# A change to a kernel

A Trainium2 kernel in raw Bass. Each change is traced through the code before it is run; then its result is given, and at the end why.

## The inputs

The reference program's inputs, by name, type and shape:

~~~text
x: float32 [16, 224, 512]
ctx_768: float32 [16, 750, 384]
L0_xattn_Wq: float32 [512, 512]
L0_xattn_bq: float32 [512]
L0_xattn_Wk: float32 [512, 384]
L0_xattn_bk: float32 [512]
L0_xattn_Wv: float32 [512, 384]
L0_xattn_bv: float32 [512]
L0_xattn_Wo: float32 [512, 512]
L0_xattn_bo: float32 [512]
L0_ffn_w1: float32 [8, 512, 256]
L0_ffn_b1: float32 [8, 256]
L0_ffn_w2: float32 [8, 256, 512]
L0_ffn_b2: float32 [8, 512]
L0_ffn_centroids: float32 [8, 512]
L0_ffn_w_route: float32 [8, 512]
~~~

## The kernel

This version passes the check below. Parts that the changes do not touch are left out, as marked.

~~~python
from contextlib import ExitStack
import concourse.bass as bass
from concourse import mybir
F32 = mybir.dt.float32
F32R = mybir.dt.float32r
ALU = mybir.AluOpType
ACT = mybir.ActivationFunctionType
AX = mybir.AxisListType
P = 128
B, NQ, D = 16, 224, 512
NKV, C = 750, 384
H, HD = 16, 32
SCALE = 1.0 / float(HD) ** 0.5
EPS = 1e-5
DC, CC = D // P, C // P
QT, QP = 2, NQ // 2
# ... lines 17 to 21 left out
KHALF = ((0, 376), (376, 374))
# ... lines 23 to 26 left out
RSQRT_STEPS = 12
SCRATCH = {}
def rsqrt(dve, done, before, src, eps, guard, v, y, tmp, first=0, last=RSQRT_STEPS):
    steps = [lambda: dve.tensor_scalar(v, src, eps, None, guard),
             lambda: dve.tensor_scalar(y.bitcast(I32), v.bitcast(I32), 1, None, ALU.logical_shift_right),
             lambda: dve.tensor_scalar(y.bitcast(I32), y.bitcast(I32), -1.0, RSQRT_SEED, ALU.mult, ALU.add)]
    for _ in range(3):
        steps += [lambda: dve.tensor_tensor(out=tmp, in0=y, in1=y, op=ALU.mult),
                  lambda: dve.scalar_tensor_tensor(out=tmp, in0=tmp, scalar=-0.5, in1=v, op0=ALU.mult, op1=ALU.mult),
                  lambda: dve.scalar_tensor_tensor(out=y, in0=tmp, scalar=1.5, in1=y, op0=ALU.add, op1=ALU.mult)]
    assert len(steps) == RSQRT_STEPS
    for n in range(first, last):
        if n:
            dve.wait_ge(done, before + n)
        steps[n]().then_inc(done, 1)
    if last == RSQRT_STEPS:
        dve.wait_ge(done, before + last)
# ... lines 44 to 46 left out
        eng.wait_ge(semaphore, n)
GROUPS = B * NG
SB, MB = 2, 3
# ... lines 50 to 56 stand in the diff
NORM_EPS2 = 1e-24
FT = E * DE // P
TB = 512
NB = B * NQ // TB
TILES = (2 * B * NQ + E * (P - 1)) // P
LC = TILES + 1
DUMP = B * NQ
W_PIECES = 2 * E
ACT_EARLY = E + 3
XG, YO = 6, 4
# ... lines 67 to 69 left out
WIDE = D + 4
# ... lines 71 to 95 left out
def expert_phase(nc, x1_d, w1, b1, w2, b2, centroids, w_route, ident_d, gates_dram, out):
    x, ctxT, wqT, bq, wkT, bk, wvT, bv, woT, bo, ident, x1 = SCRATCH["attention"]
    with ExitStack() as es:
        start = -(-nc.sbuf_base // 32) * 32
        es.enter_context(nc.sbuf_tensor("arena", [P, (nc.sbuf_top - start) // 4 - 8], F32))
        def region(at):
            here = [at]
            def take(name, shape, dt=F32):
                offset, size = here[0], 2 if dt == F16 else 4
                for n in shape[1:]:
                    size *= n
                here[0] += -(-size // 32) * 32
                return nc.alloc_sbuf_tensor_at(name, shape, dt, offset=offset)
            return take, here
        def sem(name):
            return es.enter_context(nc.semaphore(name))
        rows = nc.dram_tensor("rows_d", (2 * DUMP + YO, WIDE), F32, kind="Internal").ap()
        sb, here = region(start)
# ... lines 114 to 136 left out
        bo_s = sb("bo_s", [P, D])
        x_res = sb("x_res", [P, QT, D])
        y_T = sb("y_T", [P, DC, NQ])
        o_s = sb("o_s", [P, NQ])
        rw = sb("rw", [P, DC, 2 * E])
        mneg = sb("mneg", [XU, P], F32R)
        here[0] = zone_end = max(here[0], zone_c + 4 * E * D + 2 * (2 * TT * P + TT * LC))
        bq_s, bk_s, bv_s = sb("bq_s", [P, NG]), sb("bk_s", [P, NG]), sb("bv_s", [P, NG])
        id_s = sb("id_s", [P, P])
        lgs = sb("lgs", [P, TT, E])
        ones, own, mx = sb("ones", [P, HD]), sb("own", [P, GH]), sb("mx", [P, XU])
        stats, mv = sb("stats", [P, QT, 6]), sb("mv", [P, QT, 2])
        ve, rstd, rtmp = sb("ve", [P, QT]), sb("rstd", [P, QT]), sb("rtmp", [P, QT])
# ... lines 150 to 155 stand in the diff
        in_a, end_a = region(start)
        w1_h, w1_l = in_a("w1_h", [P, E, DC, DE], F32R), in_a("w1_l", [P, E, DC, DE], F32R)
        b1_hl, ones_r = in_a("b1_hl", [P, E, DE], F32R), in_a("ones_r", [P, P], F32R)
# ... lines 159 to 161 left out
        assert end_a[0] <= last_at
        table_t, table_x = in_a("table_t", [P, LC], I32), in_a("table_x", [P, LC], I32)
        which, which_i = in_a("which", [1, LC]), in_a("which_i", [1, LC], I32)
        count, tiles_f = in_a("count", [P, E], I32), in_a("tiles_f", [P, E])
        ends, bases = in_a("ends", [P, E]), in_a("bases", [P, E])
        need = in_a("need", [1, YO, LC], I32)
        low, high = in_a("low", [P, 2, TT], F16), in_a("high", [P, 2, TT], F16)
        above = in_a("above", [P, LC])
        empty, slot_f, later = in_a("empty", [P, LC]), in_a("slot_f", [P, LC]), in_a("later", [P, LC])
        assert end_a[0] <= zone_b
        in_b, end_b = region(zone_b)
        w2_l, w2_h = in_b("w2_l", [P, E, 2, D], F32R), in_b("w2_h", [P, E, 2, D], F32R)
        after_w2 = end_b[0]
        xg, y_raw = in_b("xg", [P, XG, WIDE]), in_b("y_raw", [P, 2, D])
        hid, hTs = in_b("hid", [P, 2, DE]), in_b("hTs", [P, 2, 2, 2, P], F32R)
        assert end_b[0] <= zone_c
        in_q, end_q = region(q_own_at)
        b1_th, b1_tl = in_q("b1_th", [2 * E, P], F32R), in_q("b1_tl", [2 * E, P], F32R)
        assert end_q[0] <= q_own_at + GH * NQ * 4
        in_t, end_t = region(after_w2)
        zero, gate4 = in_t("zero", [YO, WIDE]), in_t("gate4", [P, TT, 2, 4])
        first_of_at = end_t[0]
        first_of, cand = in_t("first_of", [P, TT, E]), in_t("cand", [P, TT, E])
        most_at = end_t[0]
        most, runner, best, gap = (in_t(name, [P, TT]) for name in ("most", "runner", "best", "gap"))
        picks, behind, all_one = in_t("picks", [P, E, 2, TT], F32R), in_t("behind", [P, P], F32R), in_t("all_one", [P, P], F32R)
        going = in_t("going", [P, E, 2 * TT])
        totals_at = end_t[0]
        run, prod, slot = in_t("run", [P, E, 2 * TT]), in_t("prod", [P, E, 2 * TT]), in_t("slot", [P, E, 2 * TT])
        after_totals = end_t[0]
        spot, spot_i, low_i = in_t("spot", [P, 2, TT]), in_t("spot_i", [P, 2, TT], I32), in_t("low_i", [P, 2, TT], I32)
        row16, tile16 = in_t("row16", [P, P, CHUNK], F16), in_t("tile16", [P, LC, TT], F16)
        hot_tok1 = in_t("hot_tok1", [P, LC, TT], F16)
        assert end_t[0] <= zone_c
        in_e, end_e = region(totals_at)
        hot_eq = in_e("hot_eq", [P, LC, TT], F16)
        assert end_e[0] <= after_totals
        in_p, end_p = region(first_of_at)
        past, landed = in_p("past", [1, LC, E - 1]), in_p("landed", [1, LC])
        assert end_p[0] <= most_at
        in_c, end_c = region(zone_c)
        b2_all = in_c("b2_all", [P, E, D])
        xTs_at = end_c[0]
        xTs = in_c("xTs", [P, 2, 2, DC, P], F32R)
        y_out = in_c("y_out", [P, YO, D])
        assert end_c[0] <= zone_end
        in_h, end_h = region(xTs_at)
        hot_row, hot_tok0 = in_h("hot_row", [P, 2 * CHUNKS, P, CHUNK], F16), in_h("hot_tok0", [P, LC, TT], F16)
        hot_tok = (hot_tok0, hot_tok1)
        assert end_h[0] <= zone_end
        S = es.enter_context(nc.psum_tensor("S", [P, SB, 512], F32))
        X = es.enter_context(nc.psum_tensor("X", [P, 2, 512], F32))
        O = es.enter_context(nc.psum_tensor("O", [P, 512], F32))
# ... lines 215 to 224 left out
        r_in, cent_ss, newton_c, cent_done = sem("r_in"), sem("cent_ss"), sem("newton_c"), sem("cent_done")
        y_stat, y_var, newton2, yn_done = sem("y_stat"), sem("y_var"), sem("newton2"), sem("yn_done")
        lg_copied = sem("lg_copied")
# ... lines 228 to 245 left out
        gate_out, need_done, safe = sem("gate_out"), sem("need_done"), sem("safe")
        ew_in = [sem(f"ew_in{n}") for n in range(W_PIECES)]
        ew_hi, ew_lo = sem("ew_hi"), sem("ew_lo")
        route, gap_exp = sem("route"), sem("gap_exp")
        place, sums_full = sem("place"), sem("sums_full")
        col_done, row_done, hot_used = sem("col_done"), sem("row_done"), sem("hot_used")
        table_step, table_done, which_done = sem("table_step"), sem("table_done"), sem("which_done")
        g_in = [sem(f"g_in{n}") for n in range(XG)]
# ... lines 254 to 257 left out
        added = [sem(f"added{n}") for n in range(YO)]
# ... lines 259 to 265 left out
        rc = y_T[:].rearrange("p c n -> p (c n)")[0:2 * E, 0:D]
# ... lines 267 to 273 left out
        def bank_of(kind, n):
            return M[:, UNITS[kind, n][0], :]
        def wait_full(eng, kind, n):
            bank, count = UNITS[kind, n]
            eng.wait_ge(misc_full[bank], count + 1)
        def wait_free(eng, kind, n):
            bank, count = UNITS[kind, n]
            eng.wait_ge(misc_free[bank], count + 1)
        def freed(kind, n):
            return misc_free[UNITS[kind, n][0]]
        def residual_of(b):
            return x_ln if b == B - 1 else x_res
# ... lines 286 to 292 stand in the diff
            return pe.matmul(out, lhs[1], rhs[0], start=False, stop=last)
        gates_of = rows[0:2 * DUMP, D:WIDE].rearrange("(t p i) d -> i p t d", p=QP, i=2)
        pieces = [(w1[e].rearrange("(c p) n -> p c n", p=P), w1_h[:, e], w1_l[:, e]) for e in range(E)]
        pieces += [(w2[e].rearrange("(c p) n -> p c n", p=P), w2_h[:, e], w2_l[:, e]) for e in range(E)]
        XT, HP, Y = S, X, M[:, 0:2, :]
        def ht(i):
            return M[:, 2, :] if i % 2 else O
        with nc.Block() as block:
            @block.sync
            def _(sp):
                def load_w(n, dst, src):
                    sp.dma_start(dst.rearrange("p (c n) -> p c n", n=D),
# ... lines 305 to 313 left out
                def load_res(b):
# ... lines 315 to 321 left out
                    sp.dma_start(x_res[0:QP, :, :], xv[b]).then_inc(res_in, 16)
                def store_x1(b):
                    for qt in range(QT):
                        wait_free(sp, f"O{qt}", b)
                    sp.dma_start(x1v[b], residual_of(b)[0:QP, :, :]).then_inc(x1_out, 16)
                def store_xn(b):
                    sp.wait_ge(yn_done, QT * (b + 1))
                    for i in range(2):
                        sp.dma_start(xnv[b, i], x_res[0:QP, :, :]).then_inc(xn_out, 16)
# ... lines 331 to 404 left out
                wait_full(sp, "O1", B - 1)
# ... lines 406 to 410 left out
                sp.wait_ge(need_done, 1)
# ... lines 412 to 417 left out
                for n in range(YO):
                    sp.wait_ge(added[n], 16 * (len(range(n, TILES, YO)) + 1))
            @block.gpsimd
            def _(pool):
                def ctx_lo_part(b, c):
# ... lines 423 to 425 left out
                    pool.tensor_tensor(out=ctx_l[:, c, :], in0=ctx_r[:, c, :], in1=ctx_h[:, c, :],
                                       op=ALU.subtract).then_inc(ctx_lo, 1)
                def add_step(g, i):
# ... lines 429 to 434 left out
                    if i == 0:
                        if g >= 2:
                            wait_full(pool, "den", g - 2)
                        pool.tensor_tensor(out=total, in0=tiles[0], in1=tiles[1], op=ALU.add).then_inc(sum_step, 1)
                    else:
                        pool.wait_ge(sum_step, 5 * g + i)
                        pool.tensor_tensor(out=total, in0=total, in1=tiles[half], op=ALU.add).then_inc(sum_step, 1)
# ... lines 442 to 445 left out
                def add_bo(b):
# ... lines 447 to 452 left out
                    for qt in range(QT):
                        x = residual_of(b)[0:QP, qt, :]
                        pool.tensor_tensor(out=x, in0=x, in1=bo_s[0:QP, :], op=ALU.add).then_inc(bo_added, 1)
# ... lines 456 to 476 left out
                def y_rsqrt(b):
# ... lines 478 to 480 left out
                    v, y, tmp, off = ve2[0:QP, :], rstd2[0:QP, :], rtmp2[0:QP, :], shift2[0:QP, :]
# ... lines 482 to 498 left out
                    sq, ln = square[0:QP, :], length[0:QP, :]
# ... lines 500 to 558 left out
                def first(g, b):
# ... lines 560 to 590 left out
                def gather(i):
                    if i >= XG:
                        pool.wait_ge(t_full, i - XG + 1)
                        pool.wait_ge(y_done, i - XG + 1)
                    pool.indirect_dma_start(out=xg[:, i % XG, :], out_offset=None, in_=rows,
                                            in_offset=bass.IndirectOffsetOnAxis(ap=table_x[:, i:i + 1], axis=0)
                                            ).then_inc(g_in[i % XG], 16)
                def add_rows(i):
# ... lines 599 to 601 left out
                    pool.indirect_dma_start(out=out[:, :],
                                            out_offset=bass.IndirectOffsetOnAxis(ap=table_t[:, i:i + 1], axis=0),
                                            in_=y_out[:, i % YO, :], in_offset=None, bounds_check=DUMP - 1,
                                            oob_is_err=False, compute_op=ALU.add).then_inc(added[i % YO], 16)
# ... lines 606 to 621 left out
            def _(act):
                def w_split(dst, raw, scale, n):
                    act.wait_ge(w_in[n], 16)
                    act.activation(dst[:, :, :], raw.rearrange("p (c n) -> p c n", n=D), ACT.Copy,
                                   scale=scale).then_inc(w_hi, 1)
                def ctx_hi_part(b, c):
# ... lines 628 to 631 left out
                    act.activation(ctx_h[:, c, :], ctx_r[:, c, :], ACT.Copy).then_inc(ctx_hi, 1)
# ... lines 633 to 636 left out
                def ln_apply(b):
                    if b >= B:
                        return
                    act.wait_ge(newton, LN_STEPS * (b + 1))
                    for qt in range(QT):
                        act.activation(x_ln[0:QP, qt, :], x_ln[0:QP, qt, :], ACT.Identity, bias=shift[0:QP, qt:qt + 1],
                                       scale=rstd[0:QP, qt:qt + 1]).then_inc(xn_done, 1)
                def xT_part(b, i):
# ... lines 645 to 649 left out
                    act.activation(xT_h[:, 2 * i:2 * i + 2, :],
                                   bank_of(f"xT{i}", b)[:, 0:2 * NQ].rearrange("p (c n) -> p c n", c=2),
                                   ACT.Copy).then_inc(xT_hi, 1)
# ... lines 653 to 661 left out
                def q_apart(g):
# ... lines 663 to 667 left out
                    for j in range(GH):
                        act.activation(q_own[:, g % 2, j, :], qh_s[:, g % 2, :], ACT.Copy,
                                       scale=own[:, j:j + 1]).then_inc(own_done, 1)
                def k_hi(g, i):
                    if g >= GROUPS:
                        return
                    off, w = KHALF[i]
# ... lines 675 to 680 left out
                def v_out(b, kt):
# ... lines 682 to 690 left out
                    act.activation(v23[0:KP, b % 2, kt, :], bank[0:KP, 2 * P:4 * P],
                                   ACT.Copy).then_inc(freed(f"V{kt}", b), 1)
                def max_out(g):
# ... lines 694 to 698 left out
                    act.activation(mneg[:, :], bank_of("mT", g)[0:XU, 0:P], ACT.Copy, scale=-1.0).then_inc(freed("mT", g), 1)
# ... lines 700 to 710 left out
                def o_copy(g):
# ... lines 712 to 716 left out
                    act.activation(o_s[:, :], O[:, 0:NQ], ACT.Copy).then_inc(ocopy_done, 1)
                def o_hi(g):
# ... lines 719 to 721 left out
                    if g >= OS:
                        wait_full(act, "O1", (g - OS) // NG)
                    act.activation(oT_h[:, g % OS, :], o_s[:, :], ACT.Identity,
                                   bias=bv_s[:, g % NG:g % NG + 1]).then_inc(oh_done, 1)
                def y_apply(b):
                    if not 0 <= b < B:
                        return
                    act.wait_ge(newton2, shifted(b))
                    if b < B - 1:
                        act.wait_ge(x1_out, 16 * (b + 1))
# ... lines 732 to 740 stand in the diff
                    if b and i == 0:
                        wait_full(act, "lg1", b - 1)
                    wait_full(act, f"yT{i}", b)
                    act.activation(y_T[:, 2 * i:2 * i + 2, :],
                                   bank_of(f"yT{i}", b)[:, 0:2 * NQ].rearrange("p (c n) -> p c n", c=2),
                                   ACT.Copy).then_inc(freed(f"yT{i}", b), 1)
# ... lines 747 to 752 left out
                act.activation(squares, rc[0:E, :], ACT.Square, accum_out=css[:, :]).then_inc(cent_ss, 1)
                ln_apply(0)
                w_split(wq_h, raw_q, SCALE, 1)
                xT_part(0, 0)
# ... lines 757 to 762 stand in the diff
                act.wait_ge(consts, 4)
                def w_part(n):
                    src, hi, lo = pieces[n]
                    act.wait_ge(ew_in[n], 16)
                    act.activation(hi, lo.bitcast(F32), ACT.Copy).then_inc(ew_hi, 1)
                def after(g):
                    if g == GROUPS - 1:
# ... lines 770 to 782 stand in the diff
                            w_part(n)
                def first(g, b):
# ... lines 785 to 790 stand in the diff
                    exps(g, 2)
                    k_hi(g + 2, 1)
                    exps(g, 3)
# ... lines 794 to 851 left out
                def fourth(g, b):
# ... lines 853 to 863 left out
                    exps(g, 4)
                    exps(g, 5)
# ... lines 866 to 874 stand in the diff
                    exps(g, 11)
                    max_out(g + 1)
                for g in range(-2, GROUPS + LAST):
                    (first, second, third, fourth)[g % NG](g, g // NG)
# ... lines 879 to 881 left out
                def x_high(i):
# ... lines 883 to 885 left out
                    act.activation(xTs[:, 0, i % 2, :, :], XT[:, i % 2, :].rearrange("p (c n) -> p c n", n=P),
                                   ACT.Copy).then_inc(xh_done, 1)
# ... lines 888 to 892 left out
                def h_high(i):
# ... lines 894 to 896 left out
                    act.activation(hTs[:, 0, i % 2, :, :], ht(i)[:, 0:DE].rearrange("p (c n) -> p c n", n=P),
                                   ACT.Copy).then_inc(hh_done, 1)
                def y_scale(i):
                    act.wait_ge(y_read, i + 1)
                    act.wait_ge(added[i % YO], 16 * (i // YO + 1))
                    act.wait_ge(g_in[i % XG], 16 * (i // XG + 1))
                    act.activation(y_out[:, i % YO, :], y_raw[:, i % 2, :], ACT.Identity,
                                   scale=xg[:, i % XG, D:D + 1]).then_inc(y_done, 1)
# ... lines 905 to 917 left out
            def _(dve):
                def w_rest(dst, hi, raw, scale, n):
                    dve.wait_ge(w_hi, n + 1)
                    dve.scalar_tensor_tensor(out=dst[:, :, :], in0=raw.rearrange("p (c n) -> p c n", n=D),
                                             scalar=scale, in1=hi[:, :, :], op0=ALU.mult,
                                             op1=ALU.subtract).then_inc(w_lo, 1)
                def ln_stats(b):
# ... lines 925 to 927 left out
                    if b:
                        dve.wait_ge(newton, LN_STEPS * b)
                    for qt in range(QT):
                        dve.bn_stats(stats[0:QP, qt, :], x_ln[0:QP, qt, :]).then_inc(ln_stat, 1)
                    dve.wait_ge(ln_stat, QT * (b + 1))
# ... lines 933 to 935 left out
                def xT_rest(b, i):
# ... lines 937 to 939 left out
                    dve.tensor_tensor(out=xT_l[:, 2 * i:2 * i + 2, :],
                                      in0=bank_of(f"xT{i}", b)[:, 0:2 * NQ].rearrange("p (c n) -> p c n", c=2),
                                      in1=xT_h[:, 2 * i:2 * i + 2, :], op=ALU.subtract).then_inc(freed(f"xT{i}", b), 1)
                def q_lo(g):
# ... lines 944 to 946 left out
                    dve.scalar_tensor_tensor(out=ql_s[:, g % 2, :], in0=bank_of("Q", g)[:, 0:NQ],
                                             scalar=bq_s[:, g % NG:g % NG + 1], in1=qh_s[:, g % 2, :], op0=ALU.add,
                                             op1=ALU.subtract).then_inc(freed("Q", g), 1)
                def k_lo(g, i):
                    if g >= GROUPS:
                        return
                    off, w = KHALF[i]
                    dve.wait_ge(kh_done, 2 * g + i + 1)
                    dve.scalar_tensor_tensor(out=kl_s[:, g % 2, off:off + w], in0=bank_of(f"K{i}", g)[:, 0:w],
                                             scalar=bk_s[:, g % NG:g % NG + 1], in1=kh_s[:, g % 2, off:off + w],
                                             op0=ALU.add, op1=ALU.subtract).then_inc(freed(f"K{i}", g), 1)
                def maximum(g, u):
# ... lines 959 to 963 left out
                    dve.tensor_reduce(mx[:, u:u + 1], X[:, :, 0:HALF[0][1]], AX.XY, ALU.max).then_inc(max_done, 1)
                def invert(g):
# ... lines 966 to 969 left out
                    dve.reciprocal(den, den).then_inc(inverted, 1)
                def normalise(g):
# ... lines 972 to 975 left out
                    dve.tensor_tensor(out=o_s[:, :], in0=o_s[:, :], in1=bank_of("den", g)[:, 0:NQ],
                                      op=ALU.mult).then_inc(freed("den", g), 1)
                def o_lo(g):
# ... lines 979 to 981 left out
                    dve.scalar_tensor_tensor(out=oT_l[:, g % OS, :], in0=o_s[:, :], scalar=bv_s[:, g % NG:g % NG + 1],
                                             in1=oT_h[:, g % OS, :], op0=ALU.add, op1=ALU.subtract).then_inc(ol_done, 1)
                def residual(b, qt):
                    if not 0 <= b < B:
                        return
                    wait_full(dve, f"O{qt}", b)
                    dve.wait_ge(bo_added, QT * b + qt + 1)
                    x = residual_of(b)[0:QP, qt, :]
# ... lines 990 to 1027 stand in the diff
                    both = bank_of(f"lg{qt}", b)[0:QP, 0:2 * E]
                    kept = lgs[0:QP, QT * b + qt, :]
                    dve.tensor_copy(kept, both[:, E:2 * E]).then_inc(lg_copied, 1)
                    dve.wait_ge(lg_copied, QT * b + qt + 1)
                    dve.scalar_tensor_tensor(out=kept, in0=both[:, 0:E], scalar=length[0:QP, qt:qt + 1], in1=kept,
                                             op0=ALU.mult, op1=ALU.add).then_inc(freed(f"lg{qt}", b), 1)
# ... lines 1034 to 1037 left out
                dve.wait_ge(c_in, 16 * C_LOADS)
                dve.tensor_scalar(bq_s[:, :], bq_s[:, :], SCALE, None, ALU.mult).then_inc(consts, 1)
                dve.tensor_reduce(own[:, :], id_s[:, :].rearrange("p (d j) -> p j d", j=GH), AX.X, ALU.add).then_inc(consts, 1)
# ... lines 1041 to 1046 stand in the diff
                w_rest(wv_l, wv_h, raw_v, 1.0, 2)
                w_rest(wo_l, wo_h, raw_o, 1.0, 3)
                def w_part(n):
                    src, hi, lo = pieces[n]
                    dve.wait_ge(ew_hi, n + 1)
# ... lines 1052 to 1069 stand in the diff
                    maximum(g + 1, 1)
                    maximum(g + 1, 2)
                    k_lo(g + 2, 0)
# ... lines 1073 to 1082 left out
                def second(g, b):
# ... lines 1084 to 1092 left out
                    invert(g - 1)
                    normalise(g - 1)
                    maximum(g + 1, 4)
# ... lines 1096 to 1101 stand in the diff
                    maximum(g + 1, 0)
                    q_lo(g + 2)
                    maximum(g + 1, 1)
# ... lines 1105 to 1135 left out
                lg, cd, ranks = lgs[0:QP, :, :], cand[0:QP, :, :], first_of[0:QP, :, :]
# ... lines 1137 to 1141 left out
                wait_free(dve, "lg1", B - 1)
                dve.tensor_reduce(m1, lg, AX.X, ALU.max).then_inc(route, 1)
                dve.wait_ge(route, 1)
                dve.tensor_tensor(out=cd, in0=lg, in1=over_e(m1), op=ALU.is_equal).then_inc(route, 1)
# ... lines 1146 to 1148 left out
                dve.tensor_reduce(bs, cd, AX.X, ALU.max).then_inc(route, 1)
# ... lines 1150 to 1152 left out
                dve.scalar_tensor_tensor(out=lg, in0=p1.bitcast(F32), scalar=MASKED, in1=lg, op0=ALU.mult,
                                         op1=ALU.add).then_inc(route, 1)
                dve.wait_ge(route, 6)
                dve.tensor_reduce(m2, lg, AX.X, ALU.max).then_inc(route, 1)
                dve.wait_ge(route, 7)
                dve.tensor_tensor(out=gp, in0=m2, in1=m1, op=ALU.subtract).then_inc(route, 1)
                dve.tensor_tensor(out=cd, in0=lg, in1=over_e(m2), op=ALU.is_equal).then_inc(route, 1)
# ... lines 1160 to 1162 left out
                dve.tensor_reduce(bs, cd, AX.X, ALU.max).then_inc(route, 1)
# ... lines 1164 to 1168 left out
                dve.tensor_scalar(g1, gp, 1.0, None, ALU.add).then_inc(route, 1)
                dve.wait_ge(route, 13)
                dve.reciprocal(g1, g1).then_inc(route, 1)
# ... lines 1172 to 1181 left out
                dve.tensor_tensor_scan(runs.rearrange("p e k -> p (e k)"), going[0:QP].rearrange("p e k -> p (e k)"), sums,
                                       0.0, ALU.mult, ALU.add).then_inc(place, 1)
                dve.wait_ge(place, 1)
                dve.tensor_scalar(count[0:QP], runs[:, :, 2 * TT - 1], float(P - 1), None, ALU.add).then_inc(place, 1)
                dve.wait_ge(place, 2)
                dve.tensor_scalar(count[0:QP], count[0:QP], 7, None, ALU.logical_shift_right).then_inc(place, 1)
                dve.wait_ge(place, 3)
                dve.tensor_copy(tiles_f[0:QP], count[0:QP]).then_inc(place, 1)
                dve.wait_ge(place, 4)
                dve.tensor_tensor_scan(ends_q, going[0:QP, 0:E, 1], tiles_f[0:QP], 0.0, ALU.mult, ALU.add).then_inc(place, 1)
                dve.wait_ge(place, 5)
                dve.tensor_tensor(out=bases_q, in0=ends_q, in1=tiles_f[0:QP], op=ALU.subtract).then_inc(place, 1)
                dve.wait_ge(place, 6)
                dve.scalar_tensor_tensor(out=prods, in0=bases_q.unsqueeze(2).broadcast_to([QP, E, 2 * TT]),
                                         scalar=float(P), in1=runs, op0=ALU.mult, op1=ALU.add).then_inc(place, 1)
                dve.wait_ge(place, 7)
                dve.tensor_tensor(out=slots, in0=prods, in1=behinds, op=ALU.subtract).then_inc(place, 1)
# ... lines 1199 to 1202 left out
                dve.tensor_reduce(spot[0:QP].rearrange("p i t -> p (i t)"), by_k(slots), AX.X, ALU.add).then_inc(place, 1)
# ... lines 1204 to 1208 left out
                dve.tensor_scalar(spot_i[0:QP], spot_i[0:QP], 7, None, ALU.logical_shift_right).then_inc(place, 1)
# ... lines 1210 to 1213 left out
                def find_columns(i):
                    if i:
                        dve.wait_ge(col_done, 2 * i)
                    dve.tensor_tensor(out=hot_eq[0:QP], in0=tile16[0:QP],
                                      in1=high[0:QP, i, :].unsqueeze(1).broadcast_to([QP, LC, TT]),
                                      op=ALU.is_equal).then_inc(col_done, 1)
                    dve.wait_ge(col_done, 2 * i + 1)
                    dve.tensor_tensor(out=hot_tok[i][0:QP], in0=hot_eq[0:QP],
                                      in1=token16[0:QP, :].unsqueeze(1).broadcast_to([QP, LC, TT]),
                                      op=ALU.mult).then_inc(col_done, 1)
                def find_rows(i, c):
                    tt, n = slice(CHUNK * c, CHUNK * (c + 1)), CHUNKS * i + c
                    dve.tensor_tensor(out=hot_row[0:QP, n], in0=row16[0:QP],
                                      in1=low[0:QP, i, tt].unsqueeze(1).broadcast_to([QP, P, CHUNK]),
                                      op=ALU.is_equal).then_inc(row_done, 1)
                dve.wait_ge(made, 12)
                dve.wait_ge(xn_out, 32 * B)
                for i in range(2):
                    find_columns(i)
                    for c in range(CHUNKS):
                        find_rows(i, c)
                dve.tensor_tensor(out=past[:, :, :], in0=iota[0:1, 0:LC].unsqueeze(2).broadcast_to([1, LC, E - 1]),
                                  in1=ends[0:1, 0:E - 1].unsqueeze(1).broadcast_to([1, LC, E - 1]),
                                  op=ALU.is_ge).then_inc(place, 1)
                dve.wait_ge(place, 16)
# ... lines 1239 to 1256 stand in the diff
                dve.tensor_scalar(later[:, :], seconds, 0.0, None, ALU.not_equal).then_inc(table_step, 1)
                dve.wait_ge(table_step, 1)
                dve.tensor_tensor(out=slot_f[:, :], in0=seconds, in1=slot_f[:, :], op=ALU.add).then_inc(table_step, 1)
                dve.wait_ge(table_step, 3)
                dve.tensor_scalar(empty[:, :], slot_f[:, :], 0.0, float(DUMP - HALF_TOKENS), ALU.is_equal,
# ... lines 1262 to 1264 left out
                dve.scalar_tensor_tensor(out=slot_f[:, :], in0=slot_f[:, :], scalar=float(HALF_TOKENS), in1=empty[:, :],
                                         op0=ALU.add, op1=ALU.add).then_inc(table_step, 1)
                dve.wait_ge(table_step, 6)
                dve.tensor_tensor(out=slot_f[:, :], in0=slot_f[:, :], in1=above[:, :], op=ALU.subtract).then_inc(table_step, 1)
                dve.wait_ge(table_step, 7)
                dve.tensor_copy(table_t[:, :], slot_f[:, :]).then_inc(table_step, 1)
                dve.scalar_tensor_tensor(out=table_x[:, :], in0=slot_f[:, :], scalar=2.0, in1=later[:, :],
# ... lines 1272 to 1278 stand in the diff
                    dve.tensor_tensor(out=xTs[:, 1, i % 2, :, :], in0=XT[:, i % 2, :].rearrange("p (c n) -> p c n", n=P),
                                      in1=xTs[:, 0, i % 2, :, :], op=ALU.subtract).then_inc(xl_done, 1)
                def h_low(i):
                    dve.wait_ge(hh_done, i + 1)
                    dve.tensor_tensor(out=hTs[:, 1, i % 2, :, :],
                                      in0=ht(i)[:, 0:DE].rearrange("p (c n) -> p c n", n=P),
                                      in1=hTs[:, 0, i % 2, :, :], op=ALU.subtract).then_inc(hl_done, 1)
                def expert_of(i):
                    return dve.value_load(which_i[0:1, i:i + 1], min_val=0, max_val=E - 1)
                def y_bias(i, e):
                    dve.wait_ge(y_full, i + 1)
                    if i >= 2:
                        dve.wait_ge(y_done, i - 1)
                    dve.tensor_tensor(out=y_raw[:, i % 2, :], in0=Y[:, i % 2, :], in1=b2_all[:, e, :],
                                      op=ALU.add).then_inc(y_read, 1)
# ... lines 1294 to 1300 stand in the diff
                    if i + 2 < TILES:
                        x_low(i + 2)
# ... lines 1303 to 1307 left out
            def _(pe):
# ... lines 1309 to 1313 left out
                def transpose_x(b, i):
# ... lines 1315 to 1317 left out
                    pe.wait_ge(xn_done, QT * (b + 1))
                    for c in range(2):
                        for qt in range(QT):
                            o = c * NQ + qt * QP
                            last = pe.transpose(out[:, o:o + QP], x_ln[0:QP, qt, P * (2 * i + c):P * (2 * i + c + 1)],
                                                id_s[0:QP, 0:QP])
                    last.then_inc(full, 1)
                def transpose_y(b, i):
# ... lines 1326 to 1337 stand in the diff
                    if not 0 <= b < B:
                        return
                    out, full = claim(f"lg{qt}", b)
# ... lines 1341 to 1343 left out
                    if qt == 0 and b == 0:
                        wait_free(pe, "rw", 0)
                    for c in range(DC):
                        last = pe.matmul(out[0:QP, 0:2 * E], y_T[:, c, QP * qt:QP * (qt + 1)], rw[:, c, :],
                                         start=c == 0, stop=c == DC - 1)
                    last.then_inc(full, 1)
                def project_k(g, i):
                    if g >= GROUPS:
                        return
                    off, w = KHALF[i]
# ... lines 1354 to 1402 left out
                def transpose_max(g):
# ... lines 1404 to 1407 left out
                    pe.transpose(out[0:XU, 0:P], mx[:, :], id_s[:, :]).then_inc(full, 1)
# ... lines 1409 to 1455 left out
                def project_o(b, qt, part):
                    if not 0 <= b < B:
                        return
                    if part == 0:
                        claim(f"O{qt}", b)
# ... lines 1461 to 1463 left out
                    out, full = M[:, UNITS[f"O{qt}", b][0], :], misc_full[UNITS[f"O{qt}", b][0]]
# ... lines 1465 to 1470 left out
                        last.then_inc(full, 1)
                pe.wait_ge(c_in, 16 * C_LOADS)
# ... lines 1473 to 1479 stand in the diff
                last.then_inc(full, 1)
                pe.wait_ge(w_lo, 1)
                pe.wait_ge(consts, 4)
                pe.wait_ge(cleared, 2)
                def after(g):
                    if g == GROUPS - 1:
                        pe.wait_ge(eb_in, 16)
                        pe.transpose(HP[0:2 * E, 0, 0:P], b1_s[:, :], id_s[:, :]).then_inc(b1_full, 1)
                def first(g, b):
# ... lines 1489 to 1629 left out
                for i in range(2):
                    pe.wait_ge(col_done, 2 * (i + 1))
# ... lines 1632 to 1637 left out
                def fold_x(i):
                    turn = i // XG + 1
                    pe.wait_ge(g_in[i % XG], 16 * turn)
# ... lines 1641 to 1731 left out
~~~

## The check

Each version is built for the chip and then run in the instruction-level simulator with its race detector on. The run must end, and the outputs must be finite and agree with the reference within bounds. A version can fail by a data race, a semaphore race, a deadlock, NaN or inf, wrong values, a read of memory that it has not written, or a refusal by the build. The simulator fills memory that was never written with NaN and refuses most reads of bytes that still belong to an earlier tile. The race detector takes semaphore waits and drains, with what follows from them, as order. Queue order serves between TensorE's matmuls and transposes, except in the row-tile case below; on another engine it does not order a compute instruction's write after an earlier compute instruction's read, whatever the distance. It also counts as data races, when nothing orders them, two engines on one PSUM bank and 32-partition quadrant, reads included; two matmuls from different row tiles of one tiling mode into one bank and quadrant; and two Pool instructions in which different Q7 cores both read or both write the same 16 partitions, the cores being counted from each operand's start partition. A wait on an engine's compute instruction covers its earlier compute instructions. Most reads of SBUF or PSUM bytes last written under another tensor's name are refused, padding included.

## Change 1, to the kernel above

~~~diff
--- before.py
+++ after.py
@@ -50,7 +50,7 @@
 OS = 5
 XU = GH * NQ // P
 LAST = 5
-LN_STEPS, Y_STEPS, LATE_STEPS = 8, 16, 2 * RSQRT_STEPS + 3
+LN_STEPS, Y_STEPS, LATE_STEPS = 8, 16, RSQRT_STEPS + 4
 LATE = B - 1
 E, DE = 8, 256
 TT = B * QT
@@ -150,6 +150,8 @@
         stats2, ve2, rstd2 = sb("stats2", [P, QT, 6]), sb("ve2", [P, QT]), sb("rstd2", [P, QT])
         rtmp2, shift2, mv2 = sb("rtmp2", [P, QT]), sb("shift2", [P, QT]), sb("mv2", [P, QT, 2])
         square, length = sb("square", [P, QT]), sb("length", [P, QT])
+        late_v, late_y, late_t = sb("late_v", [P, 2, QT]), sb("late_y", [P, 2, QT]), sb("late_t", [P, 2, QT])
+        rw_sum, rw_sums, pull = sb("rw_sum", [2 * E, 1]), sb("rw_sums", [P, 2 * E]), sb("pull", [P, 2 * E])
         css, cve, cinv, ctmp = sb("css", [E, 1]), sb("cve", [E, 1]), sb("cinv", [E, 1]), sb("ctmp", [E, 1])
         shift, power, settled = sb("shift", [P, QT]), sb("power", [P, QT]), sb("settled", [P, 1])
         assert here[0] <= nc.sbuf_top
@@ -286,7 +288,7 @@
         def roots(b):
             return Y_STEPS * min(b, LATE) + LATE_STEPS * max(0, b - LATE)
         def shifted(b):
-            return roots(b) + (LN_STEPS if b < LATE else RSQRT_STEPS + 1)
+            return roots(b) + (LN_STEPS if b < LATE else LATE_STEPS)
         def split3(pe, out, lhs, rhs, first, last):
             pe.matmul(out, lhs[0], rhs[0], start=first, stop=False)
             pe.matmul(out, lhs[0], rhs[1], start=False, stop=False)
@@ -732,9 +734,10 @@
                     else:
                         act.wait_ge(xn_out, 32 * b)
                         wait_full(act, "yT1", b - 1)
+                    scales = rstd2[0:QP, :] if b < B - 1 else late_y[0:QP, 0, :]
                     for qt in range(QT):
                         act.activation(x_res[0:QP, qt, :], residual_of(b)[0:QP, qt, :], ACT.Identity, bias=shift2[0:QP, qt:qt + 1],
-                                       scale=rstd2[0:QP, qt:qt + 1]).then_inc(yn_done, 1)
+                                       scale=scales[:, qt:qt + 1]).then_inc(yn_done, 1)
                 def yT_part(b, i):
                     if not 0 <= b < B:
                         return
@@ -757,6 +760,7 @@
                 xT_part(0, 1)
                 w_split(wv_h, raw_v, 1.0, 2)
                 wait_full(act, "rw", 0)
+                act.activation(rw_sums[0:QP, :], bank_of("rw", 0)[0:QP, 2 * E * DC:2 * E * (DC + 1)], ACT.Copy)
                 act.activation(rw[:, :, :], bank_of("rw", 0)[:, 0:2 * E * DC].rearrange("p (c e) -> p c e", e=2 * E),
                                ACT.Copy).then_inc(freed("rw", 0), 1)
                 w_split(wo_h, raw_o, 1.0, 3)
@@ -770,13 +774,16 @@
                         act.wait_ge(b1_full, 1)
                         act.wait_ge(x_full, XU * GROUPS)
                         act.activation(b1_th[:, :], HP[0:2 * E, 0, 0:P], ACT.Copy).then_inc(b1_hi, 1)
+                        yT_part(B - 2, 0)
+                        yT_part(B - 2, 1)
+                        w_part(1)
                     if g == GROUPS:
                         act.wait_ge(kst_in[1], 48 * (GROUPS // 2))
                         act.wait_ge(qst_in[1], 48 * (GROUPS // 2))
                         act.wait_ge(pv_done, 3 * GROUPS)
                         wait_full(act, "den", GROUPS - 1)
                         act.wait_ge(b1_both, 32)
-                        for n in range(ACT_EARLY):
+                        for n in range(4, ACT_EARLY):
                             w_part(n)
                     if g == GROUPS + NG - 1:
                         for n in range(ACT_EARLY, W_PIECES):
@@ -785,6 +792,9 @@
                     q_hi(g + 2)
                     q_apart(g + 2)
                     o_copy(g - 1)
+                    if g == GROUPS:
+                        w_part(2)
+                        w_part(3)
                     exps(g, 0)
                     k_hi(g + 2, 0)
                     exps(g, 1)
@@ -866,9 +876,15 @@
                     v_out(b + 1, 3)
                     exps(g, 6)
                     exps(g, 7)
-                    y_apply(b - 1)
-                    yT_part(b - 1, 0)
-                    yT_part(b - 1, 1)
+                    if b < B:
+                        y_apply(b - 1)
+                    if g == GROUPS - 1:
+                        w_part(0)
+                    else:
+                        yT_part(b - 1, 0)
+                        yT_part(b - 1, 1)
+                    if b == B:
+                        y_apply(b - 1)
                     exps(g, 8)
                     exps(g, 9)
                     exps(g, 10)
@@ -990,38 +1006,58 @@
                     dve.tensor_tensor(out=x, in0=bank_of(f"O{qt}", b)[0:QP, :], in1=x,
                                       op=ALU.add).then_inc(freed(f"O{qt}", b), 1)
                 def late_root(b):
-                    n, m = roots(b), mv2[0:QP, :, :]
-                    v, y, tmp, off = ve2[0:QP, :], rstd2[0:QP, :], rtmp2[0:QP, :], shift2[0:QP, :]
-                    sq, ln = square[0:QP, :], length[0:QP, :]
+                    n, var = roots(b), mv2[0:QP, :, 1]
+                    v, y, tmp = late_v[0:QP], late_y[0:QP], late_t[0:QP]
                     dve.wait_ge(y_var, QT * (b + 1))
                     dve.wait_ge(yn_done, QT * b)
-                    rsqrt(dve, newton2, n, m[:, :, 1], EPS, ALU.add, v, y, tmp)
-                    n += RSQRT_STEPS
-                    dve.scalar_tensor_tensor(out=off, in0=m[:, :, 0], scalar=-1.0, in1=y, op0=ALU.mult,
-                                             op1=ALU.mult).then_inc(newton2, 1)
-                    wait_free(dve, "lg1", b - 1)
-                    dve.tensor_tensor(out=sq, in0=m[:, :, 1], in1=y, op=ALU.mult).then_inc(newton2, 1)
+                    dve.tensor_scalar(v[:, 0, :], var, EPS, None, ALU.add).then_inc(newton2, 1)
+                    dve.wait_ge(newton2, n + 1)
+                    dve.reciprocal(tmp[:, 0, :], v[:, 0, :]).then_inc(newton2, 1)
                     dve.wait_ge(newton2, n + 2)
-                    dve.scalar_tensor_tensor(out=sq, in0=sq, scalar=float(D), in1=y, op0=ALU.mult,
-                                             op1=ALU.mult).then_inc(newton2, 1)
+                    dve.tensor_tensor(out=tmp[:, 0, :], in0=var, in1=tmp[:, 0, :], op=ALU.mult).then_inc(newton2, 1)
                     dve.wait_ge(newton2, n + 3)
-                    rsqrt(dve, newton2, n + 3, sq, NORM_EPS2, ALU.max, v, ln, tmp)
+                    dve.tensor_scalar(v[:, 1, :], tmp[:, 0, :], float(D), NORM_EPS2, ALU.mult, ALU.max).then_inc(newton2, 1)
+                    rsqrt(dve, newton2, n + 3, None, None, None, v, y, tmp, first=1)
+                    dve.scalar_tensor_tensor(out=shift2[0:QP, :], in0=mv2[0:QP, :, 0], scalar=-1.0, in1=y[:, 0, :],
+                                             op0=ALU.mult, op1=ALU.mult).then_inc(newton2, 1)
+                def y_stats_half(b, qt):
+                    if b:
+                        dve.wait_ge(newton2, roots(b))
+                    wait_free(dve, f"O{qt}", b)
+                    dve.bn_stats(stats2[0:QP, qt, :], residual_of(b)[0:QP, qt, :]).then_inc(y_stat, 1)
                 def y_stats(b):
                     if not 0 <= b < B:
                         return
                     if b:
                         dve.wait_ge(newton2, roots(b))
-                    for qt in range(QT):
-                        wait_free(dve, f"O{qt}", b)
-                        dve.bn_stats(stats2[0:QP, qt, :], residual_of(b)[0:QP, qt, :]).then_inc(y_stat, 1)
+                    for qt in range(b == B - 1, QT):
+                        y_stats_half(b, qt)
                     dve.wait_ge(y_stat, QT * (b + 1))
                     dve.tensor_copy(settled[:, :], ones[:, 0:1])
                     for qt in range(QT):
                         dve.bn_aggr(mv2[0:QP, qt, :], stats2[0:QP, qt, :]).then_inc(y_var, 1)
                     if b >= LATE:
                         late_root(b)
+                def last_logits(qt):
+                    wait_full(dve, f"lg{qt}", B - 1)
+                    dve.wait_ge(newton2, roots(B))
+                    n = QT * (B - 1) + 2 * qt
+                    raw, kept = bank_of(f"lg{qt}", B - 1)[0:QP, 0:2 * E], lgs[0:QP, QT * (B - 1) + qt, :]
+                    dve.scalar_tensor_tensor(out=pull[0:QP, :], in0=rw_sums[0:QP, :], scalar=mv2[0:QP, qt, 0:1], in1=raw,
+                                             op0=ALU.mult, op1=ALU.subtract).then_inc(lg_copied, 1)
+                    dve.wait_ge(lg_copied, n + 1)
+                    dve.tensor_scalar(pull[0:QP, :], pull[0:QP, :], late_y[0:QP, 0, qt:qt + 1], -1.0, ALU.mult,
+                                      ALU.mult).then_inc(lg_copied, 1)
+                    dve.wait_ge(lg_copied, n + 2)
+                    dve.scalar_tensor_tensor(out=kept, in0=pull[0:QP, 0:E], scalar=late_y[0:QP, 1, qt:qt + 1],
+                                             in1=pull[0:QP, E:2 * E], op0=ALU.mult, op1=ALU.add
+                                             ).then_inc(freed(f"lg{qt}", B - 1), 1)
+                    wait_free(dve, f"lg{qt}", B - 1)
                 def keep_logits(b, qt):
                     if not 0 <= b < B:
+                        return
+                    if b == B - 1:
+                        last_logits(qt)
                         return
                     wait_full(dve, f"lg{qt}", b)
                     dve.wait_ge(newton2, roots(b + 1))
@@ -1041,6 +1077,8 @@
                 dve.wait_ge(cent_ss, 1)
                 rsqrt(dve, newton_c, 0, css[:, :], NORM_EPS2, ALU.max, cve[:, :], cinv[:, :], ctmp[:, :])
                 dve.tensor_scalar(rc[0:E, :], rc[0:E, :], cinv[:, 0:1], None, ALU.mult).then_inc(cent_done, 1)
+                dve.wait_ge(cent_done, 1)
+                dve.tensor_reduce(rw_sum[:, :], rc[:, :], AX.X, ALU.add).then_inc(cent_done, 1)
                 w_rest(wq_l, wq_h, raw_q, SCALE, 1)
                 xT_rest(0, 0)
                 xT_rest(0, 1)
@@ -1052,18 +1090,17 @@
                     dve.tensor_tensor(out=lo, in0=lo.bitcast(F32), in1=hi, op=ALU.subtract).then_inc(ew_lo, 1)
                 def after(g):
                     if g == GROUPS - 1:
+                        w_part(0)
                         dve.wait_ge(b1_hi, 1)
                         dve.tensor_tensor(out=b1_tl[:, :], in0=HP[0:2 * E, 0, 0:P], in1=b1_th[:, :],
                                           op=ALU.subtract).then_inc(b1_lo, 1)
                     if g == GROUPS:
-                        for n in range(6):
+                        for n in range(1, 4):
                             w_part(n)
                     if g == GROUPS + 2:
                         dve.wait_ge(made, 8)
                         dve.tensor_scalar(behind[:, :], iota[:, :], float(DUMP + 1), lane[:, 0:1], ALU.add,
                                           ALU.is_le).then_inc(masks, 1)
-                        for n in range(6, 10):
-                            w_part(n)
                 def first(g, b):
                     maximum(g + 1, 0)
                     q_lo(g + 2)
@@ -1096,6 +1133,10 @@
                     o_lo(g - 1)
                     maximum(g + 1, 5)
                     residual(b - 1, 0)
+                    if g == GROUPS + 1:
+                        y_stats_half(B - 1, 0)
+                        w_part(4)
+                        w_part(5)
                     maximum(g + 1, 6)
                     residual(b - 1, 1)
                 def third(g, b):
@@ -1239,18 +1280,6 @@
                 dve.tensor_reduce(which[:, :], past[:, :, :], AX.X, ALU.add).then_inc(place, 1)
                 dve.wait_ge(place, 17)
                 dve.tensor_copy(which_i[:, :], which[:, :]).then_inc(which_done, 1)
-                dve.tensor_tensor(out=past[:, :, :], in0=past[:, :, :],
-                                  in1=tiles_f[0:1, 0:E - 1].unsqueeze(1).broadcast_to([1, LC, E - 1]),
-                                  op=ALU.mult).then_inc(place, 1)
-                dve.wait_ge(place, 18)
-                dve.tensor_reduce(landed[:, :], past[:, :, :], AX.X, ALU.add).then_inc(place, 1)
-                dve.wait_ge(place, 19)
-                for n in range(YO):
-                    dve.tensor_scalar(need[:, n, :], landed[:, :], float(YO - 1 - n), None, ALU.add).then_inc(place, 1)
-                dve.wait_ge(place, 19 + YO)
-                dve.tensor_scalar(need[:, :, :], need[:, :, :], 2, None, ALU.logical_shift_right).then_inc(place, 1)
-                dve.wait_ge(place, 20 + YO)
-                dve.tensor_scalar(need[:, :, :], need[:, :, :], 16.0, 16.0, ALU.mult, ALU.add).then_inc(need_done, 1)
                 dve.wait_ge(hot_used, 2 * CHUNKS)
                 firsts, seconds = ht(0)[:, 0:LC], ht(1)[:, 0:LC]
                 dve.tensor_copy(slot_f[:, :], firsts).then_inc(table_step, 1)
@@ -1272,7 +1301,19 @@
                                          op0=ALU.mult, op1=ALU.add).then_inc(table_step, 1)
                 dve.wait_ge(table_step, 9)
                 dve.tensor_copy(settled[:, :], ones[:, 0:1]).then_inc(table_done, 1)
-                for n in range(10, W_PIECES):
+                dve.tensor_tensor(out=past[:, :, :], in0=past[:, :, :],
+                                  in1=tiles_f[0:1, 0:E - 1].unsqueeze(1).broadcast_to([1, LC, E - 1]),
+                                  op=ALU.mult).then_inc(place, 1)
+                dve.wait_ge(place, 18)
+                dve.tensor_reduce(landed[:, :], past[:, :, :], AX.X, ALU.add).then_inc(place, 1)
+                dve.wait_ge(place, 19)
+                for n in range(YO):
+                    dve.tensor_scalar(need[:, n, :], landed[:, :], float(YO - 1 - n), None, ALU.add).then_inc(place, 1)
+                dve.wait_ge(place, 19 + YO)
+                dve.tensor_scalar(need[:, :, :], need[:, :, :], 2, None, ALU.logical_shift_right).then_inc(place, 1)
+                dve.wait_ge(place, 20 + YO)
+                dve.tensor_scalar(need[:, :, :], need[:, :, :], 16.0, 16.0, ALU.mult, ALU.add).then_inc(need_done, 1)
+                for n in range(6, 11):
                     w_part(n)
                 def x_low(i):
                     dve.wait_ge(xh_done, i + 1)
@@ -1294,7 +1335,10 @@
                 dve.wait_ge(which_done, 1)
                 x_low(0)
                 e = expert_of(0)
+                w_part(11)
                 x_low(1)
+                for n in range(12, W_PIECES):
+                    w_part(n)
                 h_low(0)
                 dve.wait_ge(b2_in, 16)
                 for i in range(TILES):
@@ -1326,12 +1370,18 @@
                     if not 0 <= b < B:
                         return
                     out, full = claim(f"yT{i}", b)
-                    pe.wait_ge(yn_done, QT * (b + 1))
+                    source = x_res
+                    if b == B - 1:
+                        source = residual_of(b)
+                        wait_free(pe, "O0", b)
+                        wait_free(pe, "O1", b)
+                    else:
+                        pe.wait_ge(yn_done, QT * (b + 1))
                     for c in range(2):
                         for qt in range(QT):
                             o = c * NQ + qt * QP
                             last = pe.transpose(out[:, o:o + QP],
-                                                x_res[0:QP, qt, P * (2 * i + c):P * (2 * i + c + 1)],
+                                                source[0:QP, qt, P * (2 * i + c):P * (2 * i + c + 1)],
                                                 id_s[0:QP, 0:QP])
                     last.then_inc(full, 1)
                 def logits(b, qt):
@@ -1473,7 +1523,9 @@
                 transpose_x(0, 0)
                 transpose_x(0, 1)
                 out, full = claim("rw", 0)
-                pe.wait_ge(cent_done, 1)
+                pe.wait_ge(cent_done, 2)
+                pe.matmul(out[0:QP, 2 * E * DC:2 * E * (DC + 1)], rw_sum[:, :].broadcast_to([2 * E, QP]), id_s[0:2 * E, 0:2 * E],
+                          start=True, stop=True)
                 for c in range(DC):
                     last = pe.transpose(out[:, 2 * E * c:2 * E * (c + 1)], rc[:, P * c:P * (c + 1)],
                                         id_s[0:2 * E, 0:2 * E])
~~~

### Trace

1. Hunks, in order.
   - `LATE_STEPS` becomes `RSQRT_STEPS + 4` = 16, and `shifted` follows it.
   - Six new SBUF tensors: `late_v/y/t`, `rw_sum`, `rw_sums`, `pull`.
   - ACT `y_apply` scales by `late_y` for b = 15.
   - ACT copies `rw_sums` from columns 64..79 of the `rw` bank.
   - ACT `w_part` 0..3 move before `after(64)`; `yT_part(14)` moves to `after(63)`; the last `yT_part` goes ahead of the last `y_apply`.
   - DVE gets a new `late_root`, `y_stats_half` and `last_logits`; `rw_sum` is reduced; the `w_part` calls are redistributed.
   - The `past`/`landed`/`need` block moves behind `table_done`.
   - PE `transpose_y(15)` reads `x_ln`; a new matmul goes into the `rw` bank.

2. Does the `newton2` count close? roots(15) = 240. The add, reciprocal, multiply and two-op scalar give 241..244. `rsqrt(..., n + 3, ..., first=1)` first waits 243 + 1 = 244; its eleven steps bring 255 and its end waits 243 + 12 = 255. The `shift2` write gives 256 = 240 + 16 = roots(16). Row 0 of `late_v` (241) and row 1 (244) are both written before step 1 reads them; `late_t` is rewritten whole after the read at 244. The overwrite of `shift2` is covered by `dve.wait_ge(yn_done, QT * b)`. The dropped wait on `lg1` guarded `length`, which is no longer written here.

3. Does the algebra of `last_logits` hold? `pull` = mean·sum − raw, then times rstd times −1 gives rstd·(raw − mean·sum), the logits of the normalised rows. Then `pull[0:E]`·`late_y[1]` + `pull[E:2E]` matches the old formula, because `late_y[1]` is rsqrt(max(D·var/(var+eps), 1e-24)). `lg_copied` stands at 30; qt 0 makes 31 and 32 and waits both, qt 1 makes 33 and 34. Reuse of `pull` is ordered by the closing `wait_free`. The values agree.

4. The `rw` bank. The matmul has K = 16, M = 112, N = 16: stationary `rw_sum` broadcast, moving identity, so row m holds the sums. It uses columns 64..79 and the transposes use 0..63 of one bank. The start flag clears bits, not data, as the Trainium skill says on its PSUM page, so nothing is lost. `rw_sum` is made under `cent_done` 2, which PE now awaits. `rw_sums` is written on ACT ahead of the `freed("rw", 0)` increment; PE awaits that before logits, and DVE awaits `lg` full, so its read is ordered.

5. `transpose_y(15)` on raw `x_ln`: `wait_free(pe, "O0", b)` and `O1` follow the two `residual` increments, which are the last writes. `y_apply(15)` only reads `x_ln` and writes `x_res`, after `xn_out` and `yT1` full of b = 14. Ordered.

6. `y_stats`: `range(b == B - 1, QT)` is range(1, 2) for b = 15, and half 0 was done in `second(65)`. `y_stat` reaches 31, then 32. The overwrite of `stats2` half 0 follows `newton2` 240, which Pool reaches after its `y_var` wait. Closed.

7. Early weight parts. ACT order is 0 (fourth 63), 1 (after 63), 2 and 3 (first 64), 4..10 (after 64), 11..15. DVE takes 0, 1..3, 4..5, 6..10, 11, 12..15, so `ew_hi` counts match. `w1_h[:, 0:4]` covers 4·4096 = 16384 bytes from `start`; the tensor that held them is in left-out lines, as are the sync loads behind `ew_in`. No fault is visible.

8. `yT_part(14)` now stands behind `act.wait_ge(b1_full, 1)`. A deadlock needs PE to claim a `yT(14)` bank before its own `after(63)`. The claim order in PE's `fourth` is left out; at g = 63 no K, Q or V units remain to be claimed for later groups, so nothing printed makes the cycle.

9. The moved `need` block. Where does `past` live? `in_p` starts at `first_of_at`, inside `in_t`, which starts at `after_w2`. `zero` takes 516·4 = 2064 bytes and `gate4` 32·2·4·4 = 1024, so `first_of_at` = `after_w2` + 3088. TILES = 8184 // 128 = 63 and LC = 64; `past` takes 64·7·4 = 1792 bytes (3088..4880) and `landed` 256 (4880..5136), on partition 0.

10. What else lies there? `xg` starts at `after_w2` too, with slots of 2064 bytes: slot 1 is 2064..4128, slot 2 is 4128..6192. Gathers 1 and 2 write all 128 partitions, partition 0 included, over `past` and `landed`.

11. What orders them? Formerly the block's reads and writes of `past` and `landed` came before `table_done`; a consumer of `table_done` was behind them, since the block waited through `place` 20 + YO. Now `table_done` is incremented by the `settled` copy, and only afterwards does DVE rewrite `past`, reduce it into `landed` and read `landed` four times. `gather(i)` for i < 6 has no wait of its own: `if i >= XG` guards both waits. It needs `table_x`, which `table_done` announces.

12. Could Pool wait for `need_done` before the first gathers? The printed waiter for `need_done` is sync: `sp.wait_ge(need_done, 1)`. Pool's calling lines (606 to 621) are left out and unchanged. `need` holds 16·k + 16 thresholds for the `added` semaphores, which concern the scatter-adds, not the gathers. Nothing printed connects the gathers to `need_done`. `place` 18 and above is awaited only on DVE in the printed lines.

13. The consequence: a DMA write by gather 1 or 2 and DVE's read-modify-write of `past` touch the same bytes of partition 0 with no order. If a gather lands first, the `past` read would also meet bytes last written under `xg`, and `past` or `landed` could damage gathered rows. The detector, going by waits, would see the unordered pair on any schedule.

14. Weighing: steps 2 to 6 close, and 7 and 8 rest on unseen lines without a sign of fault. The overlap in steps 9 to 12 is exact in bytes, and its former cover was the position before `table_done`. The forecast is a data race between the gathers into `xg` and the moved work on `past` and `landed`; an unseen Pool wait behind `need_done` would close it.

Verdict before the run: it fails with a data race (chance of passing: 20 in 100).

### Result

The version failed with a data race.

~~~text
RaceCondition: Single-core race (core 0)
WRITE(xg_143) without proper synchronization with prior op WRITE(past_171) which is DVE instruction #1224, but this WRITE is only synchronized with DVE instructions through #1223. The current op is SDMA packets on SWDGE queue 0 (qPoolDynamic) engines 0,1,2,3,4,5,6,7,8,9,10,11,12,13,14,15 (#5 on engine 0).
Prior Instruction I-14207 : DVE TensorTensor out=[dt.float32@past_171_set:[[448, 1], [1, 448]]] in=[dt.float32@past_171_set:[[448, 1], [1, 448]], dt.float32@tiles_f_131_set:[[8, 1], [0, 64], [1, 7]]] op=AluOpType.mult  update:S[place]++1
Current Instruction I-5910 :  PL DMACopy out=[dt.float32@xg_143_set+516:[[3096, 128], [1, 516]]] in=[dt.float32@rows_d_set:[[516, 7172], [1, 516]], dt.int32@table_x_127_set+1:[[64, 128], [1, 1]], R[Pool_last_index_5908]] queue=qPoolDynamic mode=Copy oob_is_err=True cce_op=AluOpType.bypass single_packet=False ant_dge_precooked=False  update:S[g_in1]+=16
~~~

## Trying a fix

Steps 9 to 13 found it: the message's `xg_143_set+516` is gather 1, its `past_171` write the moved multiply, #1224, one past #1223. `past` and `landed` need bytes outside `xg`; those of `slot`, behind `hot_eq`, keep the block late and the gathers unheld.

~~~diff
--- before.py
+++ after.py
@@ -198,8 +198,6 @@
         in_e, end_e = region(totals_at)
         hot_eq = in_e("hot_eq", [P, LC, TT], F16)
+        past, landed = in_e("past", [1, LC, E - 1]), in_e("landed", [1, LC])
         assert end_e[0] <= after_totals
-        in_p, end_p = region(first_of_at)
-        past, landed = in_p("past", [1, LC, E - 1]), in_p("landed", [1, LC])
-        assert end_p[0] <= most_at
         in_c, end_c = region(zone_c)
         b2_all = in_c("b2_all", [P, E, D])
~~~

`hot_eq`, `past` and `landed` take 4096 + 1792 + 256 = 6144 bytes, exactly `run`, `prod` and `slot`. They start 14864 bytes past `after_w2`; `xg` ends at 12384. `y_raw` and `hid` overlap them, but `y_raw` follows on DVE behind the `place` waits, and `hid` likely follows `x_low(0)`. The reads of `slot` likely end before `place` 16. The main risk is a second fault in the moved weight parts. Chance of passing: 77 in 100.

The patched version passed the check.

The run finds no race between the moved block and the gathers any more; a chip did not run the patched version. It cures the fault, adds no wait and keeps the whole change. "They start 14864 bytes past `after_w2`" is false: rounding puts `past` at 14880 and `landed` at 16672, still clear of `xg`. What the forecast calls likely of `hid` and of the reads of `slot` was a guess at left-out lines.

## Why change 1 failed

The deciding rule comes from the check: a DMA's write and another engine's access to the same bytes must be ordered by semaphore waits or drains, and a wait on an engine's compute instruction covers that instruction and its earlier compute instructions, not its later ones. In the passing kernel the block stood before `table_done`, closed by `dve.wait_ge(place, 20 + YO)`.

A chip can be harmed too: the Trainium skill's architecture page calls unsynced access to the same memory a real hazard. A gather could spoil `past`, or the multiply a gathered row (not run).

The trace in hindsight. The forecast was right, and steps 9 to 11 decided it. Step 9 is false in its byte positions, which step 14 calls exact: `take` rounds each tensor up to 32 bytes, so `zero` takes 2080, `past` lies at 3104 to 4896 and `landed` at 4896 to 5152. The overlap with slots 1 and 2 stands all the same. Step 12 left open whether Pool's unprinted calling lines waited for `need_done`; the result shows that no wait there orders gather 1 behind the multiply. Step 6 (Pool's `y_var` wait), step 7 (the sync loads and the earlier owner of the weight bytes) and step 8 (PE's claim order) rested on left-out lines; the patched version leaves those places alone and passes the check, which settles them for the simulator.

To carry over. When a block moves behind a semaphore increment, list every buffer it touches, add up which other buffers share those bytes, and check that whatever waits on that increment neither writes them nor reads those that the block writes, unless something else orders it with the block.
